# A change to a kernel

A Trainium2 kernel in Tile. Each change is traced through the code before it is run; then its result is given, and at the end why.

## The reference

~~~python
import numpy as np
import jax
import jax.numpy as jnp
def _softmax(x, axis=-1):
    return jax.nn.softmax(x, axis=axis)
def _gelu(x):
    return jax.nn.gelu(x, approximate=True)
def _silu(x):
    return jax.nn.silu(x)
def _sigmoid(x):
    return jax.nn.sigmoid(x)
def _layernorm(x, axis=-1, eps=1e-5):
    m = jnp.mean(x, axis=axis, keepdims=True)
    v = jnp.var(x, axis=axis, keepdims=True)
    return (x - m) / jnp.sqrt(v + eps)
def _scatter_add(tgt, idx, src, axis=0):
    return tgt.at[idx].add(src)
def _segment_sum(src, seg, n):
    return jax.ops.segment_sum(src, seg, n)
kernel_name = 'mk_conv_seq_d2_conv_nchw512_ba0c9a'
def setup_inputs(seed: int = 0):
    np.random.seed(seed)
    _w = jnp.asarray
    def _rec_inputs():
        import jax
        import jax.numpy as jnp
        _gk = jax.random.key(seed)
        x = -0.0003929 + 0.9999 * jax.random.normal(jax.random.fold_in(_gk, 1), (8, 512, 64, 64), jnp.float32)
        return x
    x = _rec_inputs()
    def _L0_conv_setup():
        import jax, jax.numpy as jnp
        import numpy as np
        B, C, H, W = (8, 512, 64, 64)
        K = 8
        def conv1x1(x, w, b):
            return jnp.einsum('bchw,oc->bohw', x, w) + b[None, :, None, None]
        def maxpool2x2(x):
            b, c, h, w = x.shape
            return x.reshape(b, c, h // 2, 2, w // 2, 2).max(axis=(3, 5))
        key = jax.random.key(seed)
        ks = jax.random.split(key, 9)
        Cqk, Cv = (C // K, C // 2)
        sc = lambda fan_in: 1.0 / np.sqrt(fan_in)
        return {'x': jax.random.normal(ks[0], (B, C, H, W), jnp.float32), 'Wf': jax.random.normal(ks[1], (Cqk, C), jnp.float32) * sc(C), 'bf': jnp.zeros((Cqk,), jnp.float32), 'Wg': jax.random.normal(ks[2], (Cqk, C), jnp.float32) * sc(C), 'bg': jnp.zeros((Cqk,), jnp.float32), 'Wh': jax.random.normal(ks[3], (Cv, C), jnp.float32) * sc(C), 'bh': jnp.zeros((Cv,), jnp.float32), 'Wv': jax.random.normal(ks[4], (C, Cv), jnp.float32) * sc(Cv), 'bv': jnp.zeros((C,), jnp.float32), 'gamma': jnp.float32(0.5)}
    _L0_conv_all = _L0_conv_setup()
    _L0_conv_in = {k: v for k, v in _L0_conv_all.items() if k in ('Wf', 'bf', 'Wg', 'bg', 'Wh', 'bh', 'Wv', 'bv', 'gamma', )}
    del _L0_conv_all
    def _L1_conv_setup():
        import jax, jax.numpy as jnp
        import numpy as np
        PARAM = 10.0
        EPS = 1e-10
        def delu(x):
            return PARAM * jax.nn.relu(x) + jnp.exp(PARAM * jnp.minimum(x, 0.0))
        key = jax.random.key(seed)
        ks = jax.random.split(key, 8)
        B, C, H, W = (8, 512, 64, 64)
        d = C // 8
        x = jax.random.normal(ks[0], (B, C, H, W), dtype=jnp.float32)
        wq = jax.random.normal(ks[1], (d, C), dtype=jnp.float32) * 0.02
        bq = jnp.zeros((d,), dtype=jnp.float32)
        wk = jax.random.normal(ks[2], (d, C), dtype=jnp.float32) * 0.02
        bk = jnp.zeros((d,), dtype=jnp.float32)
        wv = jax.random.normal(ks[3], (C, C), dtype=jnp.float32) * 0.02
        bv = jnp.zeros((C,), dtype=jnp.float32)
        gamma = jnp.zeros((1,), dtype=jnp.float32) + 0.5
        return {'x': x, 'wq': wq, 'bq': bq, 'wk': wk, 'bk': bk, 'wv': wv, 'bv': bv, 'gamma': gamma}
    _L1_conv_all = _L1_conv_setup()
    _L1_conv_in = {k: v for k, v in _L1_conv_all.items() if k in ('wq', 'bq', 'wk', 'bk', 'wv', 'bv', 'gamma', )}
    del _L1_conv_all
    return {
        "x": x,
        "L0_conv_Wf": _L0_conv_in["Wf"],
        "L0_conv_bf": _L0_conv_in["bf"],
        "L0_conv_Wg": _L0_conv_in["Wg"],
        "L0_conv_bg": _L0_conv_in["bg"],
        "L0_conv_Wh": _L0_conv_in["Wh"],
        "L0_conv_bh": _L0_conv_in["bh"],
        "L0_conv_Wv": _L0_conv_in["Wv"],
        "L0_conv_bv": _L0_conv_in["bv"],
        "L0_conv_gamma": _L0_conv_in["gamma"],
        "L1_conv_wq": _L1_conv_in["wq"],
        "L1_conv_bq": _L1_conv_in["bq"],
        "L1_conv_wk": _L1_conv_in["wk"],
        "L1_conv_bk": _L1_conv_in["bk"],
        "L1_conv_wv": _L1_conv_in["wv"],
        "L1_conv_bv": _L1_conv_in["bv"],
        "L1_conv_gamma": _L1_conv_in["gamma"],
    }
def reference(x, L0_conv_Wf, L0_conv_bf, L0_conv_Wg, L0_conv_bg, L0_conv_Wh, L0_conv_bh, L0_conv_Wv, L0_conv_bv, L0_conv_gamma, L1_conv_wq, L1_conv_bq, L1_conv_wk, L1_conv_bk, L1_conv_wv, L1_conv_bv, L1_conv_gamma):
    import jax
    import jax.numpy as jnp
    def _L0_conv_ref(x, Wf, bf, Wg, bg, Wh, bh, Wv, bv, gamma):
        import jax, jax.numpy as jnp
        import numpy as np
        B, C, H, W = (8, 512, 64, 64)
        K = 8
        def conv1x1(x, w, b):
            return jnp.einsum('bchw,oc->bohw', x, w) + b[None, :, None, None]
        def maxpool2x2(x):
            b, c, h, w = x.shape
            return x.reshape(b, c, h // 2, 2, w // 2, 2).max(axis=(3, 5))
        b, c, h, w = x.shape
        f = conv1x1(x, Wf, bf).reshape(b, c // K, h * w)
        g = maxpool2x2(conv1x1(x, Wg, bg))
        v = maxpool2x2(conv1x1(x, Wh, bh))
        hwp = h // 2 * (w // 2)
        g = g.reshape(b, c // K, hwp)
        v = v.reshape(b, c // 2, hwp)
        s = jnp.einsum('bcn,bcm->bnm', f, g)
        beta = jax.nn.softmax(s, axis=-1)
        o = jnp.einsum('bcm,bnm->bcn', v, beta).reshape(b, c // 2, h, w)
        return gamma * conv1x1(o, Wv, bv) + x
    def _L1_conv_ref(x, wq, bq, wk, bk, wv, bv, gamma):
        import jax, jax.numpy as jnp
        import numpy as np
        PARAM = 10.0
        EPS = 1e-10
        def delu(x):
            return PARAM * jax.nn.relu(x) + jnp.exp(PARAM * jnp.minimum(x, 0.0))
        B, C, H, W = x.shape
        N = H * W
        xf = x.reshape(B, C, N)
        Q = jnp.einsum('dc,bcn->bdn', wq, xf) + bq[None, :, None]
        K = jnp.einsum('dc,bcn->bdn', wk, xf) + bk[None, :, None]
        V = jnp.einsum('ec,bcn->ben', wv, xf) + bv[None, :, None]
        Qf = delu(Q).transpose(0, 2, 1)
        Kf = delu(K)
        KV = jnp.einsum('bmn,bcn->bmc', Kf, V)
        norm = 1.0 / jnp.einsum('bnd,bd->bn', Qf, jnp.sum(Kf, axis=-1) + EPS)
        attn = jnp.einsum('bnd,bdc,bn->bcn', Qf, KV, norm)
        attn = attn.reshape(B, C, H, W)
        return x + gamma[0] * attn
    def _gn(v, G=32, eps=1e-5):
        B_, C_, H_, W_ = v.shape
        g = v.reshape(B_, G, C_ // G, H_, W_)
        m = jnp.mean(g, axis=(2, 3, 4), keepdims=True)
        s = jnp.var(g, axis=(2, 3, 4), keepdims=True)
        return ((g - m) / jnp.sqrt(s + eps)).reshape(v.shape)
    def _ln_c(v, eps=1e-6):
        m = jnp.mean(v, axis=1, keepdims=True)
        s = jnp.var(v, axis=1, keepdims=True)
        return (v - m) / jnp.sqrt(s + eps)
    def _ln_t(v, eps=1e-5):
        m = jnp.mean(v, axis=-1, keepdims=True)
        s = jnp.var(v, axis=-1, keepdims=True)
        return (v - m) / jnp.sqrt(s + eps)
    def _to_tokens(v):
        B_, C_, H_, W_ = v.shape
        return v.reshape(B_, C_, H_ * W_).transpose(0, 2, 1)
    def _from_tokens(t, like):
        B_, C_, H_, W_ = like.shape
        return t.transpose(0, 2, 1).reshape(B_, C_, H_, W_)
    x = _L0_conv_ref(x, L0_conv_Wf, L0_conv_bf, L0_conv_Wg, L0_conv_bg, L0_conv_Wh, L0_conv_bh, L0_conv_Wv, L0_conv_bv, L0_conv_gamma)
    x = _L1_conv_ref(x, L1_conv_wq, L1_conv_bq, L1_conv_wk, L1_conv_bk, L1_conv_wv, L1_conv_bv, L1_conv_gamma)
    return x
~~~

## The kernel

This version passes the check below. Parts that the changes do not touch are left out, as marked.

~~~python
from contextlib import ExitStack
import concourse.bass as bass
import concourse.tile as tile
from concourse import mybir
from concourse._compat import with_exitstack
from concourse.masks import make_identity
F32 = mybir.dt.float32
U16 = mybir.dt.uint16
AF = mybir.ActivationFunctionType
ALU = mybir.AluOpType
AX = mybir.AxisListType
PARAM = 10.0
EPS = 1e-10
P = 128
QP = 32
CH = 512
# ... lines 17 to 39 left out
):
    nc = tc.nc
    B, C, H, W = x.shape
    N = H * W
    D = WfT.shape[1]
    CV = WhT.shape[1]
    KT = C // P
    VT = CV // P
    NCHUNK = N // CH
    M = N // 4
    MT = M // P
    NT = CH // P
    TOTAL = B * NCHUNK
    HN = CH // 2
# ... lines 54 to 56 left out
    const = ctx.enter_context(tc.tile_pool(name="const", bufs=1))
# ... lines 58 to 60 left out
    w_v = const.tile([P, VT, C], F32, name="w_v")
    b_v0 = const.tile([P, KT], F32, name="b_v0")
    g0 = const.tile([P, 1], F32, name="g0")
    w_kqk = const.tile([P, KT, 3 * D], F32, name="w_kqk")
    b_kq = const.tile([P, 2], F32, name="b_kq")
    b_v1 = const.tile([P, C], F32, name="b_v1")
    g1 = const.tile([P, 1], F32, name="g1")
# ... lines 68 to 76 left out
    gb_v0 = const.tile([P, KT], F32, name="gb_v0")
    b10_kq = const.tile([P, 2], F32, name="b10_kq")
# ... lines 79 to 89 stand in the diff
        w = {p: w_p[:, p - 1, :] for p in range(1, 21)}
        g, h, q, t, u = (spare[:, i, :] for i in range(5))
        def add(out, x, y):
            nc.vector.tensor_tensor(out, x, y, ALU.add)
        def less(out, x, y):
            nc.vector.tensor_tensor(out, x, y, ALU.subtract)
        nc.scalar.copy(w[18], a[0, 3])
        nc.scalar.copy(w[17], a[2, 1])
# ... lines 98 to 104 stand in the diff
        add(w[3], a[0, 3], w[20])
        less(w[1], g, w[3])
        less(w[2], w[8], g)
# ... lines 108 to 113 stand in the diff
        less(w[6], w[9], a[0, 2])
        less(t, a[1, 2], a[0, 2])
        less(w[10], t, w[7])
        less(w[13], a[0, 1], w[20])
# ... lines 118 to 123 stand in the diff
    def load_late():
        nc.sync.dma_start(out=w_v, in_=WvT.rearrange("(k p) o -> p k o", p=P))
        nc.sync.dma_start(out=b_v0, in_=bv0.rearrange("(k p) -> p k", p=P))
        nc.sync.dma_start(out=g0, in_=gamma0.to_broadcast([P, 1]))
# ... lines 128 to 130 left out
        for e in range(2):
            nc.sync.dma_start(out=b_kq[e * D : (e + 1) * D, e : e + 1], in_=bk.rearrange("(p o) -> p o", o=1))
            nc.sync.dma_start(
                out=b_kq[(1 - e) * D : (2 - e) * D, e : e + 1], in_=bq.rearrange("(p o) -> p o", o=1)
# ... lines 135 to 146 stand in the diff
    def run(ctx, general):
# ... lines 148 to 150 left out
        image = ctx.enter_context(tc.tile_pool(name="image", bufs=2))
        qpool = ctx.enter_context(tc.tile_pool(name="qpool", bufs=5))
        work1 = ctx.enter_context(tc.tile_pool(name="work1", bufs=1))
# ... lines 154 to 156 left out
        small = ctx.enter_context(tc.tile_pool(name="small", bufs=4))
# ... lines 158 to 160 left out
        ring = {"next": 0, "wide": 0}
        def bank(name, tag=None):
            if tag is None:
                tag = f"m{ring['next'] % ring['size']}"
# ... lines 165 to 171 stand in the diff
            w_fg = work1.tile([P, VT, CH], F32, tag="o", name="w_fg").rearrange("p v n -> p (v n)")
            w_fg = w_fg[:, 0:CH].rearrange("p (k n) -> p k n", k=KT)
            nc.scalar.dma_start(out=w_fg[:, :, 0:D], in_=WfT.rearrange("(k p) o -> p k o", p=P))
            nc.scalar.dma_start(out=w_fg[:, :, D : 2 * D], in_=WgT.rearrange("(k p) o -> p k o", p=P))
            w_h = work1.tile([P, 2, CH], F32, tag="r", name="w_h").rearrange("p i n -> p (i n)")
            w_h = w_h.rearrange("p (k n) -> p k n", k=KT)
# ... lines 178 to 181 left out
        def blocks(name, tag):
            return work1.tile([P, 4, HN], F32, tag=tag, name=name)
        LEAD = NCHUNK + 1
# ... lines 185 to 202 left out
        def waits(s):
            return TOTAL - NCHUNK <= s < TOTAL - 1
        def load_b(s):
            b, j = divmod(s, NCHUNK)
            if waits(s - 1) and s % 2:
# ... lines 208 to 213 left out
        th, es, sums, totals, rq, rtots, te, os_, to = ({} for _ in range(9))
        pxs, x_last, stored, late = [], {}, {}, {}
        kTs, xTs, pks, qq, halves, turned_halves = ({} for _ in range(6))
# ... lines 217 to 222 left out
        def image_of(a):
            b, j = divmod(a, NCHUNK)
            if j == 0 and b not in st:
                st[b] = {
                    "g": image.tile([P, MT // 2, P], F32, tag="g", name=f"g_{b}"),
                    "vT": image.tile([P, MT, CV], F32, tag="vT", name=f"vT_{b}"),
                    "ks": image.tile([P, NCHUNK], F32, tag="ks", name=f"ks_{b}"),
# ... lines 230 to 235 stand in the diff
        }
        B_SUMS = (
            ("v18", "b00", "b31", ALU.subtract), ("v14", "b00", "b01", ALU.add),
            ("v8", "b01", "b21", ALU.subtract), ("v11", "b00", "v8", ALU.add),
# ... lines 240 to 250 left out
        CHAIN = {
            1: "A", 2: "A", 5: "A", 6: "A", 9: "A", 15: "A", 18: "A",
            3: "B", 4: "B", 7: "B", 10: "B", 12: "B",
            8: "C", 13: "C", 20: "C",
# ... lines 255 to 266 stand in the diff
                if name not in v:
                    if name[0] == "b":
                        v[name] = parity(x_a[a][:, int(name[1]), :], int(name[2]))
                    else:
# ... lines 271 to 275 left out
                        elif t not in slots:
                            slots[t] = work1.tile([P, 2, HN], F32, tag=f"B{t}", name=f"v{t}_{a}")
                        v[name] = rows_of(slots[t][:, i, :])
                return v[name]
            s_early = a < LEAD - 1
            def sums(first, last):
                for i, (to_, x, y, op) in enumerate(B_SUMS[first:last]):
                    e = nc.vector if s_early and first == 0 else nc.gpsimd
                    e.tensor_tensor(operand(to_), operand(x), operand(y), op)
# ... lines 285 to 291 stand in the diff
                )
            def h(r, n):
                return acc["h"][:, n, r - 1, :]
# ... lines 295 to 301 stand in the diff
                nc.scalar.copy(acc["fg"], chains["B"])
            def first_11_21():
                for r in (1, 2):
                    nc.scalar.activation(h(r, 1), chains["C"], AF.Identity, bias=b_h[:, r - 1 : r])
            def first_10():
                nc.scalar.activation(h(1, 0), chains["D"], AF.Identity, bias=b_h[:, 0:1])
            def last_01():
# ... lines 309 to 311 left out
            def out_g():
# ... lines 313 to 321 left out
            def out_f():
# ... lines 323 to 328 left out
            def out_pool():
                vp = vps[a] = work1.tile([P, VT, P], F32, tag="vp", name=f"vp_{a}")
                m = scratch(f"hm_{a}").rearrange("p (v n) -> p v n", v=VT)
# ... lines 332 to 366 stand in the diff
        def load_f(n):
            f = work1.tile([P, CH], F32, tag="f", name=f"f_{n}")
            for e in range(2):
                nc.sync.dma_start(out=f[half(e)], in_=fs[n])
            fs[n] = f
        def split_v(a):
# ... lines 373 to 390 left out
        def sums_of_v(b):
            hm = MT // 2
            a11, a12, a21, a22 = (
                st[b]["vT"][:, bass.ts(j, hm), bass.ts(i, P)] for i in range(2) for j in range(2)
            )
            s1, s2, s3, s4 = (
                work1.tile([P, hm, P], F32, tag=f"S{i}", name=f"S{i}_{b}") for i in range(1, 5)
            )
            nc.gpsimd.tensor_tensor(s1, a21, a22, ALU.add)
            nc.gpsimd.tensor_tensor(s2, s1, a11, ALU.subtract)
# ... lines 401 to 413 stand in the diff
            g = st[s // NCHUNK]["g"]
            sc = [bank(f"s_{s}_{t}_{e}") for e in range(2)]
# ... lines 416 to 420 left out
            for e in range(2):
                nmaxs.append(small.tile([P, 1], F32, tag="nmax", name=f"nmax_{s}_{t}_{e}"))
# ... lines 423 to 429 stand in the diff
                tr = bank(f"tr_{s}_{t}_{e}").rearrange("p (i n) -> p i n", n=P)
                for i in range(MT // 2):
                    nc.tensor.transpose(tr[:, i, :], p[:, bass.ts(i, P)], ident)
# ... lines 433 to 437 left out
        def sum_of_e(s, m):
# ... lines 439 to 461 left out
                rq[s] = work1.tile([P, P], F32, tag="rq", name=f"rq_{s}")
# ... lines 463 to 466 left out
            d = rows.tile([NT, P], F32, tag="rd", name=f"rd_{s}")
# ... lines 468 to 521 left out
                nc.vector.tensor_tensor(m["u2"], m["m1"][:, 0:HN], m[6], ALU.add)
            def out_5():
                o = os_[s]
                nc.vector.tensor_tensor(o[:, 0, HN:CH], o[:, 0, HN:CH], m["u2"], ALU.add)
# ... lines 526 to 530 left out
                nc.vector.tensor_tensor(u3, m["u2"], m[7], ALU.add)
# ... lines 532 to 543 left out
        def project(s, at, t, t_store):
# ... lines 545 to 570 left out
            def add(ij, i, op):
                nc.vector.tensor_tensor(of_x(*ij), of_x(*ij), m[i], op)
            def add_rest():
                for k in range(2):
                    x = x_b[s][:, k, HN:CH]
                    nc.vector.scalar_tensor_tensor(
                        x, m[1][:, k, :], gb_v0[:, k : k + 1], x, ALU.add, ALU.add
                    )
# ... lines 579 to 594 stand in the diff
            e = s % 2
            pk = bank(f"pk_{s}")
# ... lines 597 to 615 left out
        def copy_q(s):
            q = half(1 - s % 2)
# ... lines 618 to 630 stand in the diff
            nc.gpsimd.tensor_copy(
                kT.bitcast(U16).rearrange("p t (c h) -> p h t c", h=2),
                turned_halves["k", s].rearrange("p (h t) c -> p h t c", h=2),
            )
        def split_x(s, k):
            w = halves[s, k] = work1.tile([P, 2, CH], U16, tag=f"w{k}", name=f"w_{s}_{k}")
            nc.scalar.copy(w, x_b[s][:, k, :].bitcast(U16).rearrange("p (n h) -> p h n", h=2))
        def turn_halves(s, k):
# ... lines 639 to 653 left out
        def copy_x(s):
            xTs[s] = turned.tile([P, NT, C], F32, tag="xT", name=f"xT_{s}")
            for t in range(NT):
                if t < NT // 2:
                    nc.vector.tensor_copy(xTs[s][:, t, :], pxs[t])
# ... lines 659 to 664 stand in the diff
            kTs[s] = work.tile([P, NT, D], F32, tag="kT", name=f"kT_{s}")
            nc.scalar.copy(kTs[s], pt[:, :, half(s % 2)])
        def gather(s, at, t, t_out):
            b, j = divmod(s, NCHUNK)
            G, m = st[b]["G"], {}
            def product():
                pg = m["pg"] = bank(f"pg_{s}")
                for t in range(NT):
                    nc.tensor.matmul(
                        pg[half(t % 2), :], kTs[s][:, t, :], xTs[s][:, t, :],
                        start=(t < 2), stop=(t >= NT - 2),
                    )
            def out():
                if j == 0:
                    nc.vector.tensor_copy(G, m["pg"])
                else:
                    nc.vector.tensor_tensor(G, G, m["pg"], ALU.add)
            at(t, product)
            at(t_out, out)
# ... lines 684 to 716 left out
        def turn_G(b, at, ts):
# ... lines 718 to 731 left out
            def out():
                gT = s["gT"] = work1.tile([P, KT, D], F32, tag="gT", name=f"gT_{b}")
                g2 = m["g2"]
                nc.vector.scalar_tensor_tensor(
                    gT, g2[:, :, 0:D], 1.0, g2[:, :, D:P], ALU.mult, ALU.add
                )
# ... lines 738 to 744 stand in the diff
                pkv = s["pkv"] = bank(f"pkv_{b}")
                for k in range(KT):
                    for h in range(2):
                        nc.tensor.matmul(
                            pkv[half(h), 0:hc], s["gT"][:, k, :], s["w_v1"][:, k, bass.ts(h, hc)],
                            start=(k == 0), stop=(k == KT - 1),
                        )
            def out():
                kv = s["kv"] = work1.tile([P, C], F32, tag="kv", name=f"kv_{b}")
                for h in range(2):
                    c = bass.ts(h, hc)
                    nc.vector.scalar_tensor_tensor(
# ... lines 757 to 777 stand in the diff
                rn = m["rn"] = scratch(f"rn_{pair}")
                for e in range(2):
                    row = d.rearrange("(i e) n -> e i n", e=2)[e : e + 1]
                    nc.sync.dma_start(
                        out=rn[half(e)].rearrange("p (i n) -> p i n", n=P),
                        in_=row.to_broadcast([D, NT, P]),
                    )
            def out():
                nc.vector.tensor_tensor(qq[pair], qq[pair], m["rn"], ALU.mult)
            at(t, product)
            at(t_invert, inversion)
            at(t_out, out)
        def finish(pair, ks, at, t, t_out):
            b, jp = divmod(pair, NCHUNK // 2)
            m = {}
            def product():
                kv = st[b]["kv"]
                y = m["y"] = yc.tile([P, 2, 2, CH], F32, tag="y", name=f"y_{pair}_{ks[0]}")
                for i, k in enumerate(ks):
                    for e in range(2):
                        pa = wide(f"pa_{pair}_{k}_{e}", 2 * k + e)
                        hf = half(1 - e)
                        nc.tensor.matmul(
                            pa, kv[hf, bass.ts(k, P)], qq[pair][hf, :], start=True, stop=True
                        )
                        nc.scalar.copy(y[:, i, e, :], pa)
            def out():
                nc.gpsimd.dma_start(
                    out=outr[b, :, ks[0] : ks[0] + 2, bass.ts(jp, 2 * CH)],
                    in_=m["y"].rearrange("p k e n -> p k (e n)"), accum_op=ALU.add,
                )
            at(t, product)
            if t_out is None:
                late["out"] = out
            else:
                at(t_out, out)
# ... lines 814 to 821 left out
        def place_first(s):
            place(s, *(
                work1.tile([P, 2, HN], F32, tag=f"B{k}", name=f"x1_{s}_{k}").rearrange(
# ... lines 825 to 834 left out
            e = work1.tile([P, MT, CH], F32, tag="E", name=f"x1_{s}")
# ... lines 836 to 847 left out
                late["rd"] = small.tile([P, NCHUNK // 2, NT, 2], F32, tag="rd", name="rd")
# ... lines 849 to 884 left out
        def step(s):
# ... lines 886 to 888 left out
            b_c = b - 1
            c_here = 0 <= b_c < B
            pair = (b_c * NCHUNK + j) // 2
            work = []
            ring["size"] = 4 if a < TOTAL else 8
            def at(t, fn, *args):
                work.append((t, len(work), fn, args))
            if here and s <= TOTAL - NCHUNK:
                at(0.5, load_b, s)
            if TOTAL - NCHUNK <= s < TOTAL - 1:
                at(24.9, load_b, s + 1)
# ... lines 900 to 918 stand in the diff
                    at(21.3, features, s - 1)
                    at(24.75, features_exp, s - 1)
# ... lines 921 to 927 stand in the diff
                    at(-0.39, copy_q, s - 1)
                if late_k:
# ... lines 930 to 945 stand in the diff
                    turn_G(b_c, at, (18.65, 18.75, 32.5, 38.7))
# ... lines 947 to 968 stand in the diff
                at(20.0, load_f, 0)
            if 0 <= a - 1 < TOTAL:
                early = a == NCHUNK
# ... lines 972 to 978 stand in the diff
                    at(29.25 if early else 39.0, sums_of_v, (a - 1) // NCHUNK)
# ... lines 980 to 987 stand in the diff
                    at(5.7, weigh_two, n, 0)
                    at(7.5, weigh_two, n, 2)
                    for m, t in ((2, 9.3), (4, 10.6), (6, 11.8), (8, 13.1)):
                        at(t, sum_of_e, n, m)
# ... lines 992 to 1004 stand in the diff
                    at(29.15, spread_now, n)
# ... lines 1006 to 1021 stand in the diff
                        at(37.4, split_k, s)
# ... lines 1023 to 1038 stand in the diff
            if s == TOTAL - 2:
                at(37.3, place_first, first)
            if s == TOTAL - 1:
# ... lines 1042 to 1046 left out
            if s == TOTAL:
# ... lines 1048 to 1052 left out
                at(0.2, start_kb, B - 1)
                gather(s - 1, at, 0.25, 0.35)
                at(0.4, divisors, pairs[0])
# ... lines 1056 to 1062 stand in the diff
                at(1.25, divisors, pairs[3])
# ... lines 1064 to 1074 left out
            for _, _, fn, args in sorted(work, key=lambda w: w[:2]):
                fn(*args)
        if not general:
            ring["size"] = 8
# ... lines 1079 to 1087 stand in the diff
        mybir.EngineType.PE, mybir.EngineType.DVE, mybir.EngineType.Activation,
# ... lines 1089 to 1091 left out
        run(stack, general=False)
# ... lines 1093 to 1096 left out
    with tc.tile_pool(name="row", bufs=1, space=bass.MemoryType.PSUM) as last:
# ... lines 1098 to 1112 left out
_OUT = ((8, 512, 64, 64), "float32")
def kernel(**inputs):
# ... lines 1115 to 1118 left out
    arrays, args = {}, []
    for name in _INS:
# ... lines 1121 to 1127 left out
        args.append(
            nc.dram_tensor(f"in_{name}_dram", a.shape, mybir.dt.from_np(a.dtype), kind="ExternalInput").ap()
# ... lines 1130 to 1136 left out
~~~

## The check

Each version is built for the chip and then run in the instruction-level simulator with its race detector on. The run must end, and the outputs must be finite and agree with the reference within bounds. A version can fail by a data race, a semaphore race, a deadlock, NaN or inf, wrong values, a read of memory that it has not written, or a refusal by the build. The simulator fills memory that was never written with NaN and refuses most reads of bytes that still belong to an earlier tile. Tile gives a tile its slot at its first write; tiles of one tag take their slots in the order in which the code first writes them, while other ready work may be reordered; a deadlock over slots is found when the kernel is built. The race detector takes semaphore waits and drains, with what follows from them, as order. Queue order serves between TensorE's matmuls and transposes, except in the row-tile case below; on another engine it does not order a compute instruction's write after an earlier compute instruction's read, whatever the distance. It also counts as data races, when nothing orders them, two engines on one PSUM bank and 32-partition quadrant, reads included; two matmuls from different row tiles of one tiling mode into one bank and quadrant; and two Pool instructions in which different Q7 cores both read or both write the same 16 partitions, the cores being counted from each operand's start partition. A wait on an engine's compute instruction covers its earlier compute instructions. Most reads of SBUF or PSUM bytes last written under another tensor's name are refused, padding included.

## Change 1, to the kernel above

~~~diff
--- before.py
+++ after.py
@@ -79,11 +79,11 @@
     def winograd_weights(name, a11, a12, a21, a22, shape):
         t = const.tile([P, 4] + shape, F32, name=name)
         s1, s2, s3, s4 = (t[:, i] for i in range(4))
-        def form():
-            nc.vector.tensor_tensor(s1, a21, a22, ALU.add)
-            nc.vector.tensor_tensor(s2, s1, a11, ALU.subtract)
-            nc.vector.tensor_tensor(s3, a11, a21, ALU.subtract)
-            nc.vector.tensor_tensor(s4, a12, s2, ALU.subtract)
+        def form(i):
+            nc.gpsimd.tensor_tensor(*(
+                (s1, a21, a22, ALU.add), (s2, s1, a11, ALU.subtract),
+                (s3, a11, a21, ALU.subtract), (s4, a12, s2, ALU.subtract),
+            )[i - 1])
         return {1: a11, 2: a12, 3: s4, 4: a22, 5: s1, 6: s2, 7: s3}, form
     def product_weights(w_fg, w_h, spare):
         a = {(i, k): (w_fg if i == 0 else w_h)[:, k, (i - 1) * P * (i > 0) :][:, 0:P] for i in range(3) for k in range(KT)}
@@ -98,7 +98,6 @@
         nc.scalar.copy(w[11], a[1, 3])
         nc.scalar.mul(w[12], a[1, 1], -1.0)
         add(h, a[0, 0], a[0, 2])
-        add(u, a[0, 1], a[0, 3])
         add(w[8], a[1, 0], a[1, 2])
         add(g, a[2, 0], a[2, 1])
         less(w[20], w[8], h)
@@ -108,6 +107,8 @@
         add(q, a[2, 1], a[2, 3])
         less(w[4], w[3], q)
         less(w[14], a[2, 2], w[2])
+        yield
+        add(u, a[0, 1], a[0, 3])
         less(w[5], a[0, 2], w[2])
         less(w[7], q, a[1, 3])
         less(w[9], a[1, 2], a[1, 1])
@@ -118,6 +119,7 @@
         less(w[16], a[2, 2], w[7])
         less(w[19], a[2, 3], a[1, 3])
         add(w[15], u, w[6])
+        yield
     w_v7, form_w_v7 = winograd_weights(
         "w_v7", *(w_v[:, j, bass.ts(i, C // 2)] for i in range(2) for j in range(2)), [C // 2]
     )
@@ -135,12 +137,15 @@
             )
         nc.sync.dma_start(out=b_v1, in_=bv1.rearrange("(o c) -> o c", o=1).to_broadcast([P, C]))
         nc.sync.dma_start(out=g1, in_=gamma1.to_broadcast([P, 1]))
-    def prepare_late():
-        nc.vector.tensor_scalar(gb_v0, b_v0, g0, None, ALU.mult)
-        nc.vector.tensor_scalar(w_v, w_v, g0, None, ALU.mult)
-        form_w_v7()
-        nc.vector.tensor_scalar(b10_kq, b_kq, PARAM, None, ALU.mult)
-        nc.vector.tensor_scalar(b_v1, b_v1, g1, None, ALU.mult)
+    def prepare_late(i):
+        if i == 0:
+            nc.gpsimd.tensor_scalar(w_v, w_v, g0, None, ALU.mult)
+        elif i < 5:
+            form_w_v7(i)
+        else:
+            nc.vector.tensor_scalar(gb_v0, b_v0, g0, None, ALU.mult)
+            nc.vector.tensor_scalar(b10_kq, b_kq, PARAM, None, ALU.mult)
+            nc.vector.tensor_scalar(b_v1, b_v1, g1, None, ALU.mult)
     chk = const.tile([P, 2, TOTAL], F32, name="chk")
     def half(e):
         return slice(e * D, (e + 1) * D)
@@ -165,7 +170,7 @@
                 ring["next"] += 1
             return psum.tile([P, CH], F32, tag=tag, name=name)
         def wide(name, i):
-            return bank(name, None if i < 4 or ring["size"] == 8 else f"m{i}")
+            return bank(name, None if i > 3 or ring["size"] == 8 else f"m{4 + i}")
         def scratch(name):
             return temp.tile([P, CH], F32, tag="t", name=name)
         if not general:
@@ -230,6 +235,7 @@
                     "G": image.tile([P, C], F32, tag="G", name=f"G_{b}"),
                 }
             return st[b]
+        convs, firsts, zeroth = {}, {}, {}
         B_SLOT = {
             "v18": 0, "v14": 1, "v11": 2, "v8": 3, "v13": 4, "v19": 5,
             "v12": 6, "v10": 7, "v21": 8, "v16": 9, "v20": 10, "v17": 11,
@@ -255,12 +261,14 @@
             14: "E", 17: "E",
             11: "D", 16: "D", 19: "D",
         }
-        HEADS = {1: "m4", 3: "m5", 8: "m6", 14: "m7", 11: "m7"}
+        HEADS = {1: 4, 3: 5, 8: 6, 14: 7, 11: 7}
         def parity(t, r):
             return t.rearrange("p (y r w) -> p r y w", r=2, w=W)[:, r]
-        def a_conv(a, at, here):
+        def a_conv(a):
             b, j = divmod(a, NCHUNK)
-            v, slots, chains, acc = {}, {}, {}, {}
+            v, slots, chains, acc, todo = {}, {}, {}, {}, []
+            def at(t, fn, *args):
+                todo.append((t, fn, args))
             def rows_of(t):
                 return t.rearrange("p (y w) -> p y w", w=W)
             def operand(name):
@@ -285,7 +293,8 @@
             def product(p):
                 c = CHAIN[p]
                 if p in HEADS:
-                    chains[c] = bank(f"{c}_{a}", HEADS[p])[:, 0:HN]
+                    tag = HEADS[p] - 4 * (s_early and a % 2)
+                    chains[c] = bank(f"{c}_{a}", f"m{tag}")[:, 0:HN]
                 nc.tensor.matmul(
                     rows_of(chains[c]), w_p[:, p - 1, :], operand(OPERAND[p]), start=p in HEADS,
                     stop=True, skip_group_check=True,
@@ -295,7 +304,8 @@
             def into(to_, c, op):
                 nc.vector.tensor_tensor(to_, to_, chains[c], op)
             def first_20():
-                acc["h"] = work1.tile([P, 2, VT, HN], F32, tag="h", name=f"h_{a}")
+                tag = "o" if s_early and a % 2 else "h"
+                acc["h"] = work1.tile([P, 2, VT, HN], F32, tag=tag, name=f"h_{a}")
                 nc.scalar.activation(h(2, 0), chains["A"], AF.Identity, bias=b_h[:, 1:2])
             def first_01():
                 acc["fg"] = scratch(f"fg_{a}")[:, 0:HN]
@@ -332,35 +342,41 @@
                 nc.vector.tensor_tensor(m, acc["h"][:, 0], acc["h"][:, 1], ALU.max)
                 m = m.rearrange("p v (n c) -> p c v n", c=2)
                 nc.vector.tensor_tensor(vp, m[:, 0], m[:, 1], ALU.max)
-            if s_early:
-                at(0.0, sums, 0, 4)
-            else:
-                at(3.7, sums, 0, 4)
-            at(3.8, sums, 4, 14)
+            at(8.2, sums, 0, 4)
+            at(8.21, sums, 4, 14)
+            t_first = (24.0, 24.8, 27.5) if s_early else (17.9, 18.4, 20.5)
             for i, (t, ps) in enumerate((
-                (17.87, (1, 3, 8)), (19.5, (2, 4, 14, 17)), (21.3, (5, 7, 11)), (28.3, (6, 10)),
-                (30.0, (9, 12, 13, 20)), (33.0, (16, 19, 15, 18)),
+                (t_first[0], (3, 8, 1, 14, 17, 4, 2) if s_early else (1, 3, 8, 14, 17, 2, 4)), (23.4, (5, 7, 11)), (26.4, (6, 10)),
+                (28.2, (13, 20)), (29.9, (9, 12, 16, 15, 19, 18)),
             )):
                 for n, p in enumerate(ps):
                     at(t + 0.01 * n, product, p)
-            at(18.0, first_20)
-            at(18.02, first_01)
-            at(18.04, first_11_21)
-            at(19.9, lambda: into(h(2, 1), "A", ALU.subtract))
-            at(19.91, lambda: into(h(2, 1), "B", ALU.subtract))
-            at(19.92, lambda: into(h(2, 1), "E", ALU.add))
-            at(22.6, lambda: into(acc["fg"], "A", ALU.add))
-            at(22.62, lambda: into(h(2, 0), "B", ALU.add))
-            at(23.6, first_10)
-            at(29.3, lambda: into(h(1, 1), "A", ALU.subtract))
-            at(29.32, lambda: into(h(1, 0), "B", ALU.add))
-            at(32.0, lambda: into(h(1, 0), "A", ALU.add))
-            at(32.02, lambda: into(h(1, 1), "B", ALU.subtract))
-            at(32.1, last_01)
-            at(33.5, lambda: into(h(2, 0), "D", ALU.add))
-            at(33.56, out_g)
-            at(34.2, out_f)
-            at(38.4, out_pool)
+            at(t_first[1], first_20)
+            at(t_first[1] + 0.01, first_01)
+            at(t_first[1] + 0.02, first_11_21)
+            at(t_first[2], lambda: into(h(2, 1), "E", ALU.add))
+            at(t_first[2] + 0.5, lambda: into(h(2, 1), "A", ALU.subtract))
+            at(t_first[2] + 0.51, lambda: into(h(2, 1), "B", ALU.subtract))
+            if s_early:
+                zeroth[a] = todo[0]
+                first = [todo[1]] + [x for x in todo if x[1] in (first_20, first_01, first_11_21)]
+                first += [x for x in todo if x[1] is product and x[2][0] in (1, 3, 8, 14, 17, 2, 4)]
+                first += todo[-3:]
+                todo[:] = [x for x in todo if x not in first][1:]
+                firsts[a] = sorted(first, key=lambda x: x[0])
+            at(24.7, lambda: into(acc["fg"], "A", ALU.add))
+            at(24.71, lambda: into(h(2, 0), "B", ALU.add))
+            at(24.72, first_10)
+            at(27.41, lambda: into(h(1, 1), "A", ALU.subtract))
+            at(27.42, lambda: into(h(1, 0), "B", ALU.add))
+            at(30.8, lambda: into(h(1, 0), "A", ALU.add))
+            at(30.81, lambda: into(h(1, 1), "B", ALU.subtract))
+            at(29.1, last_01)
+            at(31.7, lambda: into(h(2, 0), "D", ALU.add))
+            at(31.8, out_g)
+            at(32.2, out_f)
+            at(36.5, out_pool)
+            convs[a] = todo
         def store_f(a):
             d = fs[a] = spilled.tile([D, CH], F32, tag="f", name=f"fd_{a}")
             nc.sync.dma_start(out=d, in_=spills.pop(a)[0:D])
@@ -401,13 +417,17 @@
             nc.gpsimd.tensor_tensor(s4, a12, s2, ALU.subtract)
             nc.gpsimd.tensor_tensor(s3, a11, a21, ALU.subtract)
             st[b]["v7"] = {1: a11, 2: a12, 3: s4, 4: a22, 5: s1, 6: s2, 7: s3}
+        def exponentials():
+            if "E" not in late:
+                late["E"] = work1.tile([P, MT, CH], F32, tag="E", name="E")
+            return late["E"]
         def weigh(s, i):
             g = st[s // NCHUNK]["g"]
             sc = [wide(f"s_{s}_{i}_{e}", 2 * i + e) for e in range(2)]
             for e in range(2):
                 nc.tensor.matmul(sc[e], g[half(e), i, :], fs[s][half(e), :], start=True, stop=True)
             if i == 0:
-                es[s] = work1.tile([P, MT, CH], F32, tag="E", name=f"E_{s}")
+                es[s] = exponentials()
             for e in range(2):
                 nc.scalar.activation(es[s][:, 2 * i + e, :], sc[e], AF.Exp)
         def weigh_general(s, t):
@@ -423,7 +443,7 @@
                 nc.vector.tensor_reduce(nmaxs[e], sc[e], AX.X, ALU.max, negate=True)
             nc.vector.tensor_tensor(nmaxs[0], nmaxs[0], nmaxs[1], ALU.min)
             if t == 0:
-                es[s] = work1.tile([P, MT, CH], F32, tag="E", name=f"E_{s}")
+                es[s] = exponentials()
             for e in range(2):
                 p = scratch(f"p_{s}_{t}_{e}")
                 nc.scalar.activation(p, sc[e], AF.Exp, bias=nmaxs[0])
@@ -579,16 +599,18 @@
             def store():
                 b, j = divmod(s, NCHUNK)
                 nc.sync.dma_start(out=outr[b, :, :, bass.ts(j, CH)], in_=x_b[s])
-            for i, n in ((1, 0), (2, 1), (4, 2), (6, 3), (7, 4), (5, 6), (3, 9)):
-                at(t + 0.86 * n, product, i)
+            last = s + LEAD >= TOTAL
+            for i, n, n_last in ((1, 0, 0), (2, 1, 1), (4, 2, 2), (6, 4.4, 3), (7, 5.4, 4), (5, 7.4, 6), (3, 9.4, 9)):
+                at(t + 0.86 * (n_last if last else n), product, i)
+            t_evict, t_add = ((3.45, 6.05), (5.6, 6.3, 8.2, 8.6)) if last else ((4.6, 7.2), (6.2, 6.7, 8.5, 8.9))
             at(t + 0.9, evict, (0, 0))
-            at(t + 3.45, evict, (1, 0))
-            at(t + 6.05, evict, (1, 1))
+            at(t + t_evict[0], evict, (1, 0))
+            at(t + t_evict[1], evict, (1, 1))
             at(t + 3.8, add, (0, 0), 2, ALU.add)
-            at(t + 5.6, add, (1, 0), 7, ALU.add)
-            at(t + 6.3, add, (1, 0), 4, ALU.subtract)
-            at(t + 8.2, add, (1, 1), 7, ALU.add)
-            at(t + 8.6, add_rest)
+            at(t + t_add[0], add, (1, 0), 7, ALU.add)
+            at(t + t_add[1], add, (1, 0), 4, ALU.subtract)
+            at(t + t_add[2], add, (1, 1), 7, ALU.add)
+            at(t + t_add[3], add_rest)
             if s < TOTAL - 1:
                 at(t_store, store)
         def features(s):
@@ -618,13 +640,14 @@
             nc.scalar.copy(qq[s // 2][q, :], kk[q, :])
         def split_k(s):
             k = half(s % 2)
-            w = halves["k", s] = work1.tile([P, 2, CH], U16, tag="w2", name=f"wk_{s}")
+            w = work1.tile([P, 4, CH], U16, tag="h", name=f"wk_{s}")
+            halves["k", s] = w
+            w = w[:, 0:2]
             nc.scalar.copy(w[k], kk[k].bitcast(U16).rearrange("p (n h) -> p h n", h=2))
         def turn_k_halves(s):
-            u = work1.tile([P, 2 * NT, P], U16, tag="u2", name=f"uk_{s}")
-            u = u.rearrange("p i c -> p (i c)")[:, 0 : 2 * NT * D]
+            u = halves["k", s][:, 2]
             u = turned_halves["k", s] = u.rearrange("p (i c) -> p i c", c=D)
-            w = halves["k", s][half(s % 2)]
+            w = halves["k", s][half(s % 2), 0:2]
             nc.sync.dma_start_transpose(out=u, in_=w.rearrange("p h n -> p (h n)"))
         def join_k(s):
             kT = kTs[s] = work.tile([P, NT, D], F32, tag="kT", name=f"kT_{s}")
@@ -659,6 +682,7 @@
                 else:
                     nc.scalar.copy(xTs[s][:, t, :], pxs[t])
         def turn_k(s):
+            ring["next"] += s < TOTAL - 1
             pt = bank(f"pkT_{s}").rearrange("p (t n) -> p t n", n=P)
             for t in range(NT):
                 nc.tensor.transpose(pt[:, t, :], kk[:, bass.ts(t, P)], ident)
@@ -738,7 +762,7 @@
                 nc.vector.tensor_scalar(gT, gT, g1, None, ALU.mult)
             for t, fn in zip(ts, (split, turn, join, out)):
                 at(t, fn)
-        def make_KV(b, at, t, t_out):
+        def make_KV(b, at, t, t_out, t_copy):
             s = st[b]
             hc = C // 2
             def product():
@@ -757,21 +781,24 @@
                         kv[half(h), c], b_v1[half(h), c], s["ksum"][half(h)], s["pkv"][half(h), 0:hc],
                         ALU.mult, ALU.add,
                     )
-                nc.gpsimd.tensor_copy(kv[half(1), 0:hc], kv[half(0), 0:hc])
                 nc.vector.tensor_copy(kv[half(0), hc:C], kv[half(1), hc:C])
+            def copy():
+                kv = s["kv"]
+                nc.scalar.copy(kv[half(1), 0:hc], kv[half(0), 0:hc])
             at(t, product)
             at(t_out, out)
+            at(t_copy, copy)
         def normalize(pair, at, t, t_invert, t_out):
             m = {}
             def product():
-                pd = m["pd"] = bank(f"pd_{pair}", "m4")[:, 0:P]
+                pd = m["pd"] = bank(f"pd_{pair}")[:, 0:P]
                 for i in range(NT):
                     nc.tensor.matmul(
                         pd[bass.ts(i, QP), :], kb[:, D - QP // 2 : D + QP // 2],
                         qq[pair][:, bass.ts(i, P)], start=True, stop=True,
                     )
             def inversion():
-                rd = work1.tile([P, P], F32, tag="rq", name=f"rq_pd_{pair}")
+                rd = scratch(f"rq_pd_{pair}")[:, 0:P]
                 nc.vector.reciprocal(rd, m["pd"])
                 d = rows.tile([2 * NT, P], F32, tag="rn", name=f"rn_{pair}_row")
                 nc.sync.dma_start(out=d, in_=rd[0 : P : QP // 2, :])
@@ -900,19 +927,24 @@
             if 0 <= a and a + 2 < LEAD:
                 at(0.0, load_a, a + 2)
             if LEAD <= a + 1 < TOTAL:
-                at(38.5, load_a, a + 1)
+                at(32.15, load_a, a + 1)
             if c_here and here and j == 0:
                 at(0.6, load_wv1, b_c)
             if here:
                 ts = {
+                    1: (0.0, None), 2: (1.7, 4.0), 3: (3.45, None), 6: (8.8, 11.9), 5: (10.5, 14.0),
+                    7: (12.2, 14.3), 4: (13.9, 15.9),
+                } if a <= TOTAL else {
                     1: (0.0, None), 2: (1.7, 4.0), 3: (3.9, None), 6: (14.4, 16.1), 5: (16.2, 20.5),
                     7: (17.9, 21.8), 4: (19.6, 22.5),
                 }
                 if s == 0:
                     ts.update({5: (4.0, 4.6), 6: (4.1, 4.5), 7: (4.2, 4.7), 4: (4.3, 4.8)})
                 attend(s, at, ts)
-                at(-0.6, sums_of_e, s, 3)
-                at(0.3, sums_of_e, s, 4)
+                at(-0.15 if a <= TOTAL and s else -0.6, sums_of_e, s, 3)
+                at(5.6 if a <= TOTAL and s else 0.3, sums_of_e, s, 4)
+                if a <= TOTAL and s:
+                    at(-0.1, sums_of_e, s, 2)
             if 0 <= s - 1 < TOTAL:
                 late_k = waits(s - 1)
                 if late_k:
@@ -921,7 +953,7 @@
                     at(26.2, features_sum, s - 1)
                     at(26.25, copy_q, s - 1)
                 elif here:
-                    at(0.1, copy_q, s - 1)
+                    at(11.95 if a <= TOTAL else 0.1, copy_q, s - 1)
                 else:
                     at(-0.5, features_exp, s - 1)
                     at(-0.4, features_sum, s - 1)
@@ -930,16 +962,18 @@
                     for i, k in enumerate((2, 3, 0, 1)):
                         at(13.2 + 0.1 * i, join_x, s - 1, k)
                 elif here:
-                    at(-0.45, join_x, s - 1, 3)
-                    at(1.8, join_x, s - 1, 0)
-                    at(2.3, join_x, s - 1, 1)
+                    at(11.9 if a <= TOTAL else -0.45, join_x, s - 1, 3)
+                    at(12.0 if a <= TOTAL else 1.8, join_x, s - 1, 0)
+                    at(12.1 if a <= TOTAL else 2.3, join_x, s - 1, 1)
+                    if a <= TOTAL:
+                        at(11.8, join_x, s - 1, 2)
                 if here:
                     if late_k:
                         at(29.3, turn_k, s - 1)
                     else:
                         at(3.6, join_k, s - 1)
                 if here:
-                    gather(s - 1, at, *((30.9, 32.6) if late_k else (12.6, 13.5)))
+                    gather(s - 1, at, *((30.9, 32.6) if late_k else (15.8, 17.6) if a <= TOTAL else (12.6, 13.5)))
             if c_here and here and j == 0:
                 at(3.6 if a < TOTAL else 0.2, start_kb, b_c)
                 if a < TOTAL:
@@ -947,22 +981,31 @@
                 else:
                     turn_G_now(b_c, at, 19.5)
                 if a >= TOTAL:
-                    make_KV(b_c, at, 21.4, 24.2)
+                    make_KV(b_c, at, 21.4, 24.2, 24.2)
             if s == TOTAL - NCHUNK:
                 at(8.0, late["out"])
             if c_here and here and j == 1 and a <= TOTAL:
-                make_KV(b_c, at, 5.5, 5.55)
+                make_KV(b_c, at, 5.5, 5.55, 7.9)
             if c_here and here and j == 0:
-                normalize(pair, at, 16.15 if a < TOTAL else 12.65, 16.18 if a < TOTAL else 13.7, 38.6)
+                normalize(pair, at, 16.1 if a < TOTAL else 12.65, 17.58 if a < TOTAL else 13.7, 35.9 if a < TOTAL else 38.6)
             if c_here and here and j % 2 == 1 and j < NCHUNK - 1:
-                normalize(pair + 1, at, 16.15 if a <= TOTAL else 12.65, 16.18 if a < TOTAL else 22.6 if a <= TOTAL else 13.7, 38.6)
+                normalize(pair + 1, at, 16.1 if a <= TOTAL else 12.65, 17.58 if a < TOTAL else 22.6 if a <= TOTAL else 13.7, 35.9 if a < TOTAL else 38.6)
             if c_here and here and j % 2 == 1:
                 cover = a == TOTAL
-                finish(pair, (0, 1), at, 21.4 if cover else 9.2, 24.9 if cover else 22.6)
-                finish(pair, (2, 3), at, 32.4 if cover else 10.9, None if cover else 22.7)
+                finish(pair, (0, 1), at, 21.4 if cover else 8.0, 24.9 if cover else 8.15 if a < TOTAL else 22.6)
+                finish(pair, (2, 3), at, 32.4 if cover else 8.1, None if cover else 25.4 if a < TOTAL else 22.7)
             if 0 <= a < TOTAL:
-                a_conv(a, at, here)
-                at(36.95, store_f, a)
+                if a + 2 < LEAD - 1:
+                    a_conv(a + 2)
+                    at(30.7, *zeroth[a + 2][1:2], *zeroth[a + 2][2])
+                if a >= LEAD - 1:
+                    a_conv(a)
+                for t, fn, args in firsts.pop(a + 1, []) + convs.pop(a):
+                    at(t, fn, *args)
+                if here:
+                    at(37.65, store_f, a)
+                if 0 < a <= LEAD:
+                    at(5.0, store_f, a - 1)
             if 0 <= s + 2 < TOTAL and s >= -1:
                 at(10.0, load_f, s + 2)
             if s == -2:
@@ -972,7 +1015,7 @@
                 if early:
                     at(29.2, a_turn, a - 1)
                 else:
-                    at(18.6, split_v, a - 1)
+                    at(18.5, split_v, a - 1)
                     at(18.7, turn_v, a - 1)
                     at(32.0, join_v, a - 1)
                 if a % NCHUNK == 0:
@@ -980,8 +1023,9 @@
             if s == -2:
                 at(34.3, weigh_two, 0, 0)
                 at(34.4, weigh_two, 0, 2)
-                for m, t in ((2, 34.5), (4, 34.6), (6, 35.3), (8, 35.4)):
-                    at(t, sum_of_e, 0, m)
+            if s == -1:
+                for m in (2, 4, 6, 8):
+                    at(21.6, sum_of_e, 0, m)
             if after:
                 n = s + 1
                 if here:
@@ -992,13 +1036,13 @@
                 if not here:
                     t, t_invert = 24.85, 24.86
                 elif s == 0:
-                    t, t_invert = 24.75, 24.76
+                    t, t_invert = 20.5, 20.6
                 elif a == TOTAL:
                     t, t_invert = 21.2, 22.6
                 elif a > TOTAL and s % 2 == 0:
                     t, t_invert = 19.55, 19.6
                 else:
-                    t, t_invert = 16.1 if j % 2 == 1 and c_here else 17.85, 18.0
+                    t, t_invert = 16.0, 17.5
                 at(t, total, n)
                 at(t_invert, invert, n)
                 if n < 1:
@@ -1006,16 +1050,17 @@
                 elif by_quarters(n):
                     at(t_invert + 0.01, spread_inverses, n)
                 if not general:
-                    at(26.0 if t_invert > 22 else 21.5, look, n)
+                    at(17.55 if 17.4 < t_invert < 18 and a < TOTAL else 26.0 if t_invert > 22 else 21.5, look, n)
                 ts = {0: (29.2, 29.3, 33.5, 33.52), 1: (29.35, 29.4, 31.7, 31.8)}
-                for i, t in zip((1, 0, 3, 2), ts.get(n, (24.3, 26.0, 27.3, 29.2))):
+                for i, t in zip((1, 0, 3, 2), ts.get(n, (36.6, 24.0, 32.3, 25.2) if a < TOTAL else (24.3, 26.0, 27.3, 29.2))):
                     at(t, normalize_block, n, i // 2, i % 2)
-                at(33.6, sums_of_e, n, 1)
-                at(36.0, sums_of_e, n, 2)
+                at(36.7 if a < TOTAL and n else 33.6, sums_of_e, n, 1)
+                if not (a < TOTAL and n):
+                    at(36.0, sums_of_e, n, 2)
             if here:
-                project(s, at, 24.8, 37.6)
+                project(s, at, *((20.9, 31.15) if a < TOTAL else (24.8, 37.6)))
                 if not waits(s):
-                    at(35.0, features, s)
+                    at(33.0 if a < TOTAL else 35.0, features, s)
                     if s < TOTAL - 1:
                         at(37.2, features_exp, s)
                         at(37.3, features_sum, s)
@@ -1023,16 +1068,16 @@
                         at(37.5, turn_k_halves, s)
                 if s < TOTAL - 1:
                     for i, k in enumerate((2, 3, 0, 1)):
-                        at(33.8 + i, split_x, s, k)
-                        at(33.9 + i, turn_halves, s, k)
-                    if not waits(s):
+                        at((30.0 if a < TOTAL else 33.8) + i, split_x, s, k)
+                        at((30.1 if a < TOTAL else 33.9) + i, turn_halves, s, k)
+                    if not waits(s) and a >= TOTAL:
                         at(37.35, join_x, s, 2)
                 else:
                     at(40.4, turn_x, s)
             if not general and s == -LEAD:
                 at(0.1, load_late)
-            if not general and s == -5:
-                at(0.0, prepare_late)
+            if not general and -7 <= s < -1:
+                at(8.22, prepare_late, s + 7)
             first = TOTAL - NCHUNK
             if s == TOTAL - 4:
                 at(30.0, load_wv1, B - 1)
@@ -1056,7 +1101,7 @@
                 turn_G_now(B - 1, at, 0.5)
                 at(0.6, divisors, pairs[1])
                 at(0.7, invert_divisors, 0)
-                make_KV(B - 1, at, 0.9, 1.2)
+                make_KV(B - 1, at, 0.9, 1.2, 1.2)
                 at(1.0, spread, pairs[0])
                 at(1.1, divisors, pairs[2])
                 at(1.15, spread, pairs[1])
@@ -1079,9 +1124,17 @@
             busy = bank("busy")[:, 0:P]
             for _ in range(18):
                 nc.tensor.matmul(busy, ones, ones, start=True, stop=True)
-            product_weights(w_fg, w_h, work1.tile([P, 2, P * 4], F32, tag="T1", name="spare").rearrange("p i n -> p (i n)").rearrange("p (i n) -> p i n", n=P))
+            weights = product_weights(w_fg, w_h, work1.tile([P, 2, P * 4], F32, tag="T1", name="spare").rearrange("p i n -> p (i n)").rearrange("p (i n) -> p i n", n=P))
         load_a(0)
         load_a(1)
+        for a in range(2):
+            a_conv(a)
+            if not general:
+                next(weights)
+            _, fn, args = zeroth[a]
+            fn(*args)
+        for _, fn, args in firsts.pop(0):
+            fn(*args)
         for s in range(-LEAD, TOTAL + 1):
             step(s)
     ENGINES = {
~~~

### Trace

1. Hunks in order.
- `winograd_weights`: `form(i)` emits one sum on GpSimd, on const SBUF tiles.
- `product_weights`: becomes a generator with two yields; `add(u, ...)` moves behind the first.
- `prepare_late(i)`: split in six, `w_v` scaled on GpSimd.
- `wide`: indices 0..3 map to banks m4..m7, others to the ring.
- `HEADS`, `a_conv`: own todo list; early odd chunks use m0..m3 and tag "o" for `h`; new times for products and evictions.
- `exponentials`: one persistent "E" tile.
- `project`: new times.
- `split_k`, `turn_k_halves`: one [P, 4, CH] U16 tile in tag "h".
- `turn_k`: advances the ring.
- `make_KV`: copy moves to ScalarE at `t_copy`.
- `normalize`: any ring bank, `rd` from `scratch`.
- `step`: times for loads, sums, gather, joins, stores, convolution, weights.
- Start: `a_conv(0)`, `a_conv(1)`, two `next(weights)`, first wave of chunk 0.

2. Generator. Does the first wave read weights not yet formed? Two calls of `next(weights)` reach both yields, so no StopIteration and all weights precede `firsts.pop(0)`. `u` is used only in `add(w[15], u, w[6])`, after its new place. Closed.

3. `prepare_late`. `-7 <= s < -1` gives i = 0..5. i = 0 scales `w_v`; 1..4 form s1, s2, s3, s4 in dependency order; 5 does the three VectorE scalings at s = -2. `load_late` is at s = -9, and the first `project` is at s = 0. The GpSimd operands are SBUF and all start at partition 0, so each Q7 core stays on its own 16 partitions. Closed.

4. Early bookkeeping. For a < 8, `todo[0]` is `sums(0, 4)` and `todo[1]` is `sums(4, 14)`. `todo[-3:]` at that point is the three `into(h(2, 1), ...)` entries. `[1:]` drops the zeroth, which steps 0..5 put at 30.7 for a+2; the x load for a+2 is at 0.0 of the same step. Chunks 0 and 1 are served before the loop. `convs.pop(a)` finds every a: 0..7 from early calls, 8 and up from `if a >= LEAD - 1`. Closed.

5. Banks. Odd early chunks hold m0..m3 from step a-1 until 31.8 or so of step a; even ones m4..m7. At a = 7, `weigh_two(0, 0)` at 34.3 takes m4..m7 and `weigh_two(0, 2)` at 34.4 takes the ring, after chunk 7's last `into` at 31.7 and `out_f` at 32.2. In the steady state `weigh_two` at 5.7 and `finish` at 8.0 precede the chain heads at 17.9. No cycle appears in the printed lines.

6. The persistent E tile. Does `weigh_two(n, 0)` at 5.7 overwrite values of chunk s still needed? For 0 < s and a <= TOTAL, the last `sums_of_e(s, 4)` is at 5.6 and product 3 at 3.45; products 6, 5, 7, 4 come later. The bodies of `sums_of_e` and `attend` are left out, so which of those read the sums rather than E cannot be shown. Before, an E tile with one slot already forced the older one out by then. The printed times are consistent.

7. `split_k`. The tag "h" tile needs 4·512·2 = 4096 bytes; `h` needs 2·2·256·4 = 4096. The transpose reads planes 0:2, written on that half by `split_k`, and writes plane 2 (512 elements = 8·64). `out_pool` at 36.5 reads `h` before 37.4, and `join_k` at 3.6 precedes the next `first_20`. Closed.

8. `make_KV` copy: 7.9 precedes `finish` at 8.0; in the equal-time calls `out` is appended before `copy`. Operands are SBUF on ScalarE. Closed. `store_f`: chunks 0..8 stored at 5.0 of the following step, 9 onward at 37.65; each once. `rd` in `scratch`: the temp pool's `bufs` is left out, so its slots cannot be counted.

9. Convolution times. Chains accumulate: `start=p in HEADS`, heads 1, 3, 8, 14, 11. Each eviction takes whatever the chain holds by then. Old order: products 1, 3, 8 at 17.87 to 17.89; `first_20` at 18.0 and `first_01` at 18.02; products 2, 4, 14, 17 at 19.5 onward. So `h(2, 0)` was seeded with P1 and `fg` with P3.

10. New order, chunk a = 0: products 3 (24.0), 8, 1, 14, 17, 4 (24.05), 2 (24.06); then `first_20` at 24.8 and `first_01` at 24.81. `firsts` is sorted by time, so code order is exactly this. `CHAIN` puts 2 in "A" and 4 in "B". `first_20` now reads P1+P2 and `first_01` reads P3+P4. Middle chunk a = 20: 1, 3, 8, 14, 17, 2 (17.95), 4 (17.96), then `first_20` at 18.4. Same result. The last chunk does likewise.

11. Is the extra term taken out later? `h(2, 0)` next receives B at 24.71, after product 7 at 23.41: P3+P4+P7, as before. It then receives D at 31.7: 11, 16, 19, as before. `fg` receives A = P1+P2+P5 at 24.7, as before. Nothing printed removes P2 from `h(2, 0)` or P4 from `fg`. `last_01` and `out_f` have left-out bodies, but the diff does not touch them.

12. Tail. Old: 9, 12, 13, 20 at 30.0; `into(h(1, 0), "A", ALU.add)` at 32.0; then 16, 19, 15, 18 at 33.0. That addend was P1+P2+P5+P6+P9. New: 9, 12, 16, 15, 19, 18 at 29.9 to 29.95, and the same `into` at 30.8. Chain A now also holds P15 and P18 (both "A" in `CHAIN`), so `h(1, 0)` gains P15+P18. C with 13 and 20 is complete at 28.21 before `last_01` at 29.1. B with 12 is as before.

13. Are those terms zero? w[2] = `less(w[2], w[8], g)` and w[18] is a copy of `a[0, 3]`: random weights, so no. Tile keeps read-after-write and write-after-read in code order, so the reads see exactly these sums. Both wrong seeds arise on every chunk and in both runs, since `general` does not change the times.

14. Effect: f is wrong, so scores and softmax are wrong, and both h rows are wrong, so v is wrong. These errors are of the size of the values themselves and reach the output with gamma 0.5. Larger scores may overflow the exponential without maximum, but `look` and the general run exist for that case, which still ends finite and wrong.

15. Ranking: the mistimed evictions are certain on every schedule. A slot deadlock in the temp pool or an inf on the way is only possible. The forecast is finite output that disagrees with the reference.

Verdict before the run: it gives wrong values (chance of passing: 7 in 100).

### Result

The version produced NaN or inf.

~~~text
NonfiniteError: dt.float32@s_3_0_1_1543_set:[[512, 128], [1, 512]]_acted has 1 nonfinite elements, 0.00152587890625%
~~~

## Why change 1 failed

Another version passed the same check. Against the failing version (the hunks that bear on the fault; 2 others are left out):

~~~diff
--- before.py
+++ after.py
@@ -346,8 +346,9 @@
             at(8.21, sums, 4, 14)
             t_first = (24.0, 24.8, 27.5) if s_early else (17.9, 18.4, 20.5)
             for i, (t, ps) in enumerate((
-                (t_first[0], (3, 8, 1, 14, 17, 4, 2) if s_early else (1, 3, 8, 14, 17, 2, 4)), (23.4, (5, 7, 11)), (26.4, (6, 10)),
-                (28.2, (13, 20)), (29.9, (9, 12, 16, 15, 19, 18)),
+                (t_first[0], (3, 8, 1, 14, 17) if s_early else (1, 3, 8, 14, 17)),
+                (28.25 if s_early else 18.43, (4, 2) if s_early else (2, 4)), (23.4, (5, 7, 11)), (26.4, (6, 10)),
+                (28.2, (13, 20, 9)), (29.9, (12, 16, 19)), (30.82, (15, 18)),
             )):
                 for n, p in enumerate(ps):
                     at(t + 0.01 * n, product, p)
@@ -355,8 +356,8 @@
             at(t_first[1] + 0.01, first_01)
             at(t_first[1] + 0.02, first_11_21)
             at(t_first[2], lambda: into(h(2, 1), "E", ALU.add))
-            at(t_first[2] + 0.5, lambda: into(h(2, 1), "A", ALU.subtract))
-            at(t_first[2] + 0.51, lambda: into(h(2, 1), "B", ALU.subtract))
+            at(t_first[2] + (1.9 if s_early else 0.5), lambda: into(h(2, 1), "A", ALU.subtract))
+            at(t_first[2] + (1.91 if s_early else 0.51), lambda: into(h(2, 1), "B", ALU.subtract))
             if s_early:
                 zeroth[a] = todo[0]
                 first = [todo[1]] + [x for x in todo if x[1] in (first_20, first_01, first_11_21)]
@@ -369,7 +370,7 @@
             at(24.72, first_10)
             at(27.41, lambda: into(h(1, 1), "A", ALU.subtract))
             at(27.42, lambda: into(h(1, 0), "B", ALU.add))
-            at(30.8, lambda: into(h(1, 0), "A", ALU.add))
+            at(29.15, lambda: into(h(1, 0), "A", ALU.add))
             at(30.81, lambda: into(h(1, 1), "B", ALU.subtract))
             at(29.1, last_01)
             at(31.7, lambda: into(h(2, 0), "D", ALU.add))
~~~

The rule comes from the code: a chain accumulates (`start=p in HEADS`), so each eviction takes every product issued before it. The failing order puts products 2 and 4 ahead of the first evictions: 24.05 and 24.06 against 24.8 on early chunks, 17.95 and 17.96 against 18.4 later. `nc.scalar.copy(acc["fg"], chains["B"])` therefore seeds `fg` with P3+P4 instead of P3, and nothing printed removes P4.

`fg` supplies both f and g, so their scores grow. `weigh` applies `nc.scalar.activation(es[s][:, 2 * i + e, :], sc[e], AF.Exp)` with no maximum subtracted. The message names `s_3_0_1`, which matches `s_{s}_{i}_{e}`, and its fraction is one of 128·512 = 65536 values. One score evidently passed about 88.7, where fp32 exp becomes inf.

Two further sums were wrong: `h(2, 0)` held P2, and `h(1, 0)` received P15 and P18.

The repair issues 4 and 2 after the seeds (28.25 early, 18.43 later). It moves the early subtractions of A and B behind them, advances 9, delays 15 and 18 to 30.82, and takes A into `h(1, 0)` at 29.15. That cures the sums rather than silencing the check. A chip would be harmed too: the wrong additions are in the program itself (not run).

The trace in hindsight. Steps 9 to 13 reached the cause, and the passing version has repaired all three sums. Step 14 went wrong: "`look` and the general run exist for that case, which still ends finite and wrong." It assumed that a later fallback excuses an inf in the first run. The check also counts inf "on the way", and `weigh` has no `bias`, while `weigh_general` passes `bias=nmaxs[0]`.

Step 14 also called the error the size of the values without adding it up. From `less(w[20], w[8], h)`, `add(w[3], a[0, 3], w[20])` and `less(w[4], w[3], q)`, w[4] is a sum of seven weight blocks: 4+1+2. With weight variance 1/512 over 128 channels, P4 has variance about 128·7/512 = 1.75 even for a single x block as operand, against 1 for f itself. A score over 64 channels then has a spread near 8·2.75 = 22 if the terms are independent, so 88 is about four spreads. With 65536 scores per bank, step 15 should not have ranked inf as merely possible.

To carry over. When products of an accumulating chain are moved across its evictions, recount each eviction's sum. If a wrong sum feeds an exponential without maximum subtraction, estimate its size before forecasting finite wrong values.
